# A change to a kernel

A Trainium2 kernel in raw Bass. Each change is traced through the code before it is run; then its result is given, and at the end why.

## The inputs

From the reference program:

~~~python
kernel_name = 'mk_vit_tower_d4_tok_img1024_r4_1d1927'
~~~

The reference program's inputs, by name, type and shape:

~~~text
x: float32 [16, 3, 96, 96]
L0_tok_cls_token: float32 [1, 1, 256]
L0_tok_cls_pos_embedding: float32 [1, 1, 256]
L0_tok_ln1_g: float32 [768]
L0_tok_ln1_b: float32 [768]
L0_tok_W: float32 [768, 256]
L0_tok_bias: float32 [256]
L0_tok_ln2_g: float32 [256]
L0_tok_ln2_b: float32 [256]
L0_attn_Wq: float32 [256, 256]
L0_attn_bq: float32 [256]
L0_attn_Wk: float32 [256, 256]
L0_attn_bk: float32 [256]
L0_attn_Wv: float32 [256, 256]
L0_attn_bv: float32 [256]
L0_attn_Wo: float32 [256, 256]
L0_attn_bo: float32 [256]
L0_attn_Weq: float32 [256, 256]
L0_attn_beq: float32 [256]
L0_attn_Wek: float32 [256, 256]
L0_attn_bek: float32 [256]
L0_attn_amp_w: float32 [16, 256]
L0_attn_amp_b: float32 [16]
L0_attn_ph_w: float32 [16, 256]
L0_attn_ph_b: float32 [16]
L0_attn_mix_w: float32 [16, 16, 16]
L0_attn_mix_b: float32 [16, 16]
L0_attn_ln_g: float32 [256]
L0_attn_ln_b: float32 [256]
L0_ffn_router_weight: float32 [16, 256]
L0_ffn_router_bias: float32 [16]
L0_ffn_gate_up_proj: float32 [16, 256, 512]
L0_ffn_gate_up_bias: float32 [16, 512]
L0_ffn_down_proj: float32 [16, 256, 256]
L0_ffn_down_bias: float32 [16, 256]
L1_attn_wq: float32 [2, 256, 128]
L1_attn_wk: float32 [2, 256, 128]
L1_attn_wv: float32 [2, 256, 128]
L1_attn_wo: float32 [2, 128, 256]
L1_ffn_Wr: float32 [256, 8]
L1_ffn_W1: float32 [8, 256, 352]
L1_ffn_W2: float32 [8, 256, 352]
L1_ffn_W3: float32 [8, 352, 256]
L2_attn_Wq: float32 [256, 256]
L2_attn_bq: float32 [256]
L2_attn_Wk: float32 [256, 256]
L2_attn_bk: float32 [256]
L2_attn_Wv: float32 [256, 256]
L2_attn_bv: float32 [256]
L2_attn_Wo: float32 [256, 256]
L2_attn_bo: float32 [256]
L2_ffn_w_ln1: float32 [256]
L2_ffn_w_ln2: float32 [256]
L2_ffn_W_kvd: float32 [256, 64]
L2_ffn_W_qd: float32 [256, 64]
L2_ffn_W_ku: float32 [64, 128]
L2_ffn_W_qu: float32 [64, 128]
L2_ffn_W_vu: float32 [64, 256]
L2_ffn_W_ropeq: float32 [64, 128]
L2_ffn_W_ropek: float32 [256, 128]
L2_ffn_W_o: float32 [256, 256]
L2_ffn_Wg_s: float32 [256, 256]
L2_ffn_Wu_s: float32 [256, 256]
L2_ffn_Wd_s: float32 [256, 256]
L2_ffn_Wg_r: float32 [7, 256, 256]
L2_ffn_Wu_r: float32 [7, 256, 256]
L2_ffn_Wd_r: float32 [7, 256, 256]
L2_ffn_W_router: float32 [256, 7]
L2_ffn_routing_bias: float32 [7]
L3_attn_in_proj_weight: float32 [768, 256]
L3_attn_in_proj_bias: float32 [768]
L3_attn_out_proj_weight: float32 [256, 256]
L3_attn_out_proj_bias: float32 [256]
L3_ffn_router_w: float32 [8, 256]
L3_ffn_w1: float32 [8, 256, 1024]
L3_ffn_w2: float32 [8, 1024, 256]
~~~

## The kernel

This version passes the check below. Parts that the changes do not touch are left out, as marked.

~~~python
from contextlib import ExitStack
import numpy as np
import concourse.bass as bass
from concourse import mybir
F32 = mybir.dt.float32
F32R = mybir.dt.float32r
U32 = mybir.dt.uint32
ALU = mybir.AluOpType
ACT = mybir.ActivationFunctionType
AX = mybir.AxisListType
P = 128
IMAGES, SEQ, D = 16, 37, 256
# ... lines 13 to 20 left out
KT = D // P
# ... lines 22 to 30 left out
L1_E, L1_HID, L1_PAD = 8, 352, 384
L2_E = 8
L3_E, L3_FF, L3_TOP = 8, 1024, 2
CHUNK = TOKENS * L3_TOP // L3_E
# ... lines 35 to 42 left out
WEIGHTS = {
# ... lines 44 to 46 left out
    "l1": [(n, KT * D) for n in ("l1_q", "l1_k", "l1_v", "l1_o")] + [("l1_router", KT * L1_E)],
    "l2": [(n, KT * D) for n in ("l2_q", "l2_k", "l2_v", "l2_o")],
# ... lines 49 to 54 left out
LATER_AT, LATER_COLS = offsets(WEIGHTS["l2"] + WEIGHTS["mla"])
# ... lines 56 to 63 left out
ROW_AT, ROW_COLS = offsets([
# ... lines 65 to 145 left out
def ordered(eng, sem, start=0):
# ... lines 147 to 169 left out
def build(nc, a, out):
    with ExitStack() as ctx:
        names = set()
        retired = []
        def sb(name, shape, dt=F32, where=ctx):
            return where.enter_context(nc.sbuf_tensor(name, shape, dt))
        def sem(name, where=None):
            assert name not in names
            names.add(name)
            if where is None:
                return ctx.enter_context(nc.semaphore(name))
            retired.append(nc.alloc_semaphore(name))
            return retired[-1]
# ... lines 183 to 189 left out
        row_sb = sb("row_sb", [P, ROW_COLS])
# ... lines 191 to 202 left out
        def row(name, n=None):
            at, width = ROW_AT[name]
            return row_sb[:, at:at + (n or width)]
        def const(name):
            at, width = CONST_AT[name]
            return const_sb[:, at:at + width]
# ... lines 209 to 218 left out
        def group_stats(dve, link, signal, wait, bufs, src, tiles, s_var, rms=False, parts=1):
# ... lines 220 to 341 left out
        def tokens():
            with ExitStack() as st:
# ... lines 344 to 369 left out
                with nc.Block() as block:
                    @block.sync
                    def _(sp):
# ... lines 373 to 379 left out
                        sp.dma_start(row_sb[:, FIRST_ROW:], a["rows"][:, FIRST_ROW:]
# ... lines 381 to 384 left out
                    def _(act):
# ... lines 386 to 390 left out
                        for t in range(TILES):
                            patches(act, t, t % 2 == 1)
                            if t == 2:
                                act.dma_start(rows3[2:3, :], a["rows"][:, ROW_AT["tok_b"][0]:ROW_AT["tok_b"][0] + D])\
                                    .then_inc(s_tokb, 16)
                                act.dma_start(row_sb[:, 0:FIRST_ROW],
# ... lines 397 to 755 left out
        def project(tag, layer, jobs, v_terms, v_bias=None, v_tm=None, pads=(), between=None, prepare=None, then=None, layers=(), made=True):
# ... lines 757 to 760 left out
            RING = 4
# ... lines 762 to 765 left out
            with ExitStack() as st:
# ... lines 767 to 772 left out
                s_unit, s_v, s_vout, s_vd, s_pads, s_t, s_sum = (
                    sem(f"{tag}_{n}", st) for n in ("unit", "v", "vout", "vd", "pads", "t", "sum"))
# ... lines 775 to 1365 left out
        def tiled_experts(tag, w_in, E, top, widths, router, bias=None, clipped=False, down_b=None,
                          dense=None, source=None, then=None, after=None):
            NT = (TOKENS * top + E * (P - 1)) // P
            RING, ROWS, YS = 4, 4, 3
            S, first = (0, 0) if dense is None else (TILES, 1)
            source = xn if source is None else source
            MT, H = len(widths), sum(widths)
# ... lines 1373 to 1377 left out
            full = [m for m in range(MT) if widths[m] == P]
            parts = [(P, 0, len(full) * P)] + [(widths[m], m * P, (m + 1) * P) for m in range(MT) if widths[m] < P]
            NP = len(parts)
            y_rows = nc.dram_tensor(f"{tag}_y_scratch", [NT * P + top * PADDED, D], F32).ap()
            with ExitStack() as st:
# ... lines 1383 to 1395 left out
                if dense is None:
                    down_w, s_dw, down_ready = sb(f"{tag}_down_w", [P, E, MT * D], where=st), sem(f"{tag}_dw", st), 16
# ... lines 1398 to 1416 left out
                xg_tm = sb(f"{tag}_xg_tm", [P, ROWS, D], where=st)
                xg_fm = sb(f"{tag}_xg_fm", [P, 2, KT, P], where=st)
                gate_sb = sb(f"{tag}_gate_sb", [P, 2, MT * P], where=st)
                hid = sb(f"{tag}_hid", [P, 2, MT * P], where=st)
                y_tm = sb(f"{tag}_y_tm", [P, YS, D], where=st)
# ... lines 1422 to 1425 left out
                up_sb = sb(f"{tag}_up_sb", [P, 2, MT * P], where=st) if clipped else None
# ... lines 1427 to 1439 left out
                s_xt, s_xfm, s_gate, s_up, s_silu, s_hid, s_down, s_ytm, s_add, s_diag, s_sum = (
                    sem(f"{tag}_{n}", st) for n in ("xt", "xfm", "gate", "up", "silu", "hid", "down", "ytm", "add", "diag", "sum"))
# ... lines 1442 to 1445 left out
                s_x = [sem(f"{tag}_x{u}", st) for u in range(ROWS)]
                s_y = [sem(f"{tag}_y{u}", st) for u in range(YS)]
                s_back = [sem(f"{tag}_back{t}", st) for t in range(TILES)]
                vector, gpsimd, tensor, scalar = norm_parts(h, xn, follow=values_of(after, value_terms(f"{after}_v")))
# ... lines 1450 to 1454 left out
                def bring_back(eng, tiles):
                    for u in range(YS):
                        eng.wait_ge(s_y[u], 16 * len(range(u, NT, YS)))
# ... lines 1458 to 1460 left out
                with nc.Block() as block:
                    @block.sync
                    def _(sp):
                        sp.dma_start(x_dram.rearrange("(t p) d -> p t d", p=P), source[:, :, :]).then_inc(s_xd, 16)
                        if dense is None:
                            sp.dma_start(down_w[:, :, :],
                                         a[w_in][:, :, width:width + MT * D].rearrange("e p n -> p e n"))\
                                .then_inc(s_dw, 16)
                        sp.wait_ge(s_expert, 1)
                        for n in range(NT):
                            if n >= RING:
                                if clipped:
                                    sp.wait_ge(s_least, MT * (n - RING + 1))
                                    sp.wait_ge(s_upb, MT * (n - RING + 1))
# ... lines 1475 to 1486 left out
                    def _(pool):
# ... lines 1488 to 1506 left out
                        def gather(n):
                            pool.indirect_dma_start(xg_tm[:, n % ROWS, :], None, x_dram,
                                                    bass.IndirectOffsetOnAxis(ap=rows_u[:, n, 0:1], axis=0))\
                                .then_inc(s_x[n % ROWS], 16)
                        for n in range(ROWS):
                            gather(n)
                        pool.wait_ge(s_to, 1)
                        for n in range(NT + 2):
                            if n + ROWS < NT:
                                pool.wait_ge(s_xt, n + 1)
                                gather(n + ROWS)
                            if n >= 2:
                                e = n - 2
                                pool.wait_ge(s_ytm, S + e + 1)
                                pool.indirect_dma_start(y_rows, bass.IndirectOffsetOnAxis(ap=rows_u[:, e, 1:2], axis=0),
                                                        y_tm[:, e % YS, :], None).then_inc(s_y[e % YS], 16)
# ... lines 1523 to 1525 left out
                    def _(pe):
# ... lines 1527 to 1565 left out
                        def turn(n):
                            pe.wait_ge(s_x[n % ROWS], 16 * (n // ROWS + 1))
                            if n >= 2:
                                pe.wait_ge(s_xfm, x_steps * (n - 1))
                            for k in range(KT):
                                mm = pe.transpose(ps[:, 2 + n % 2, k * P:(k + 1) * P],
                                                  xg_tm[:, n % ROWS, k * P:(k + 1) * P], ident)
# ... lines 1573 to 1585 left out
                        for n in range(S + NT + 1):
# ... lines 1587 to 1589 left out
                            elif r < NT:
# ... lines 1591 to 1593 left out
                                w_n, x_n = ring[:, r % RING, :], xg_fm[:, r % 2, :, :]
                            if r < NT:
                                for which, s_made in ((0, s_gate), (1, s_up)):
                                    if n >= 1:
                                        if clipped:
                                            pe.wait_ge(s_upb if which else s_least, MT * n)
                                        else:
                                            pe.wait_ge(s_hid if which else s_silu, NP * n)
                                    for m in range(MT):
# ... lines 1603 to 1616 left out
                            if n >= 1:
# ... lines 1618 to 1621 left out
                                for m in range(MT):
# ... lines 1623 to 1627 left out
                                    mm = pe.matmul(ps[:, 4 + e % 2, 0:D], hid[0:widths[m], e % 2, m * P:(m + 1) * P],
                                                   own, start=(m == 0), stop=(m == MT - 1))
# ... lines 1630 to 1646 left out
                    def _(act):
# ... lines 1648 to 1661 left out
                        def copy_x(n):
# ... lines 1663 to 1665 left out
                            if dense is None:
                                act.activation(xg_fm[:, n % 2, :, :].rearrange("p k r -> p (k r)"),
                                               ps[:, 2 + n % 2, 0:KT * P], ACT.Copy).then_inc(s_xfm, 1)
                                return
                            for k in range(KT):
                                act.activation(xg_fm[:, n % 2, k, :], ps[:, 2 + n % 2, k * P:(k + 1) * P], ACT.Copy,
# ... lines 1672 to 1674 left out
                        for n in range(S + NT + 1):
# ... lines 1676 to 1678 left out
                            if n < NT and clipped:
                                act.wait_ge(s_least, MT * (n + 1))
# ... lines 1681 to 1685 left out
                                for m in range(MT):
                                    c = bias_at + MT + m
# ... lines 1688 to 1700 left out
                            if n >= 1:
# ... lines 1702 to 1705 left out
                                else:
                                    slot, turn = (e - S) % YS, (e - S) // YS
# ... lines 1708 to 1716 left out
                    def _(dve):
# ... lines 1718 to 1754 left out
                        def hidden(n):
# ... lines 1756 to 1759 left out
                            for rows, c0, c1 in parts:
                                dve.tensor_tensor(hid[0:rows, n % 2, c0:c1], ps[0:rows, 1, c0:c1],
# ... lines 1762 to 1880 left out
                        for n in range(NT):
                            if clipped:
# ... lines 1883 to 1885 left out
                                for m in range(MT):
# ... lines 1887 to 1890 left out
                                dve.wait_ge(s_upb, MT * (n + 1))
# ... lines 1892 to 1897 left out
                                dve.scalar_tensor_tensor(out=hid[:, n % 2, :], in0=up_sb[:, n % 2, :], scalar=1.0,
# ... lines 1899 to 1933 left out
        def column_experts(tag, held, w_in, E, top, H, R, gu_by, dn_by, after, ahead=()):
            G = P // R
            NS = -(-((TOKENS * top + E * (R - 1)) // R) // G)
            NT = NS * G
            ROWS, YS = 4, 3
            MT = -(-H // P)
            GU = 2 * KT * H
            CE = E + E % 2
            ROUND = float(3 * 2 ** 22)
            steps = -(-TOKENS // R)
            w_all, s_all, all_ready = held
            y_rows = nc.dram_tensor(f"{tag}_y_scratch", [NS * P + top * PADDED, D], F32).ap()
            with ExitStack() as st:
                lg = sb(f"{tag}_lg", [P, TILES, E], where=st)
                red = sb(f"{tag}_red", [P, TILES], where=st)
                probs = sb(f"{tag}_probs", [P, TILES, E], where=st)
                tables = sb(f"{tag}_tables", [P, 2, P], F32R, where=st)
                chosen = sb(f"{tag}_chosen", [P, TILES + 1, CE], F32R, where=st)
                pick = sb(f"{tag}_pick", [P, top, TILES, E], where=st)
                picked = sb(f"{tag}_picked", [P, top, TILES, E], where=st)
                over = sb(f"{tag}_over", [P, E, steps], where=st)
                upto = sb(f"{tag}_upto", [P, E, E], where=st)
                count, ends, starts = (sb(f"{tag}_{n}", [P, E], where=st) for n in ("count", "ends", "starts"))
                past = sb(f"{tag}_past", [NT, E], where=st)
                number = sb(f"{tag}_number", [NT, 1], where=st)
                tile_e = sb(f"{tag}_tile_e", [NT, 1], U32, where=st)
                at_e = sb(f"{tag}_at_e", [P, TILES, E], where=st)
                at = sb(f"{tag}_at", [P, top * TILES], where=st)
                nearest = sb(f"{tag}_nearest", [P, top * TILES], where=st)
                slot_of = sb(f"{tag}_slot_of", [P, top * TILES], where=st)
                row_of = sb(f"{tag}_row_of", [P, top * TILES], where=st)
                hits = sb(f"{tag}_hits", [P, top, TILES, P], F32R, where=st)
                room = w_sb[:, FIRST_COLS:FIRST_COLS + top * TILES * P]
                diag = room.rearrange("p (n r) -> p n r", r=P)
                in_slot = sb(f"{tag}_in_slot", [P, top * TILES, NS], where=st)
                marks = sb(f"{tag}_marks", [P, top * TILES, 2, NS], F32R, where=st)
                sums = sb(f"{tag}_sums", [P, 2, NS], where=st)
                spare = sb(f"{tag}_spare", [P, NS], where=st)
                to_row = sb(f"{tag}_to_row", [P, NS], where=st)
                rows_u = sb(f"{tag}_rows_u", [P, NS, 2], U32, where=st)
# ... lines 1974 to 1984 stand in the diff
                (s_chain, s_raw, s_exp, s_tables, s_zero, s_pad, s_chosen, s_cnt, s_expert, s_in, s_marks,
                 s_hits, s_sums, s_rows, s_to, s_xd) = (
                    sem(f"{tag}_r{n}", st) for n in ("chain", "raw", "exp", "tables", "zero", "pad", "chosen", "cnt",
                                                     "expert", "in", "marks", "hits", "sums", "rows", "to", "xd"))
# ... lines 1989 to 1995 stand in the diff
                s_back = [sem(f"{tag}_back{t}", st) for t in range(TILES)]
                vector, gpsimd, tensor, scalar = norm_parts(h, xn, follow=values_of(after, value_terms(f"{after}_v")))
                real = [P if t < TILES - 1 else LAST for t in range(TILES)]
                pairs = [(i, t) for i in range(top) for t in range(TILES)]
                unit = {"dve": 1, "act": 1, "pool": 1, "sp": 16}
                mine = {who: ([c + 1 for c, w in enumerate(gu_by) if w == who],
                              [c + 1 for c, w in enumerate(dn_by) if w == who]) for who in unit}
                def gate_at(n):
                    return ps[:, 2 * (n % 2), 0:H]
                def up_at(n):
                    return ps[:, 2 * (n % 2) + 1, 0:H]
                def held_by(eng, n, c):
                    return eng.value_load(tile_e[n * G + c:n * G + c + 1, 0:1], min_val=0, max_val=E - 1)
                def whole(e, c0, c1):
                    return w_all[:, bass.ds(e, 1), c0:c1].rearrange("p e n -> p (e n)")
                def bring_back(eng, tiles):
                    for u in range(YS):
                        eng.wait_ge(s_y[u], 16 * len(range(u, NS, YS)))
                    src = y_rows[NS * P:, :].rearrange("(i t p) d -> p i t d", i=top, p=P)
                    for t in tiles:
                        eng.dma_start(back[0:real[t], :, t, :], src[0:real[t], :, t, :]).then_inc(s_back[t], 16)
                with nc.Block() as block:
                    @block.sync
                    def _(sp):
                        sp.dma_start(x_dram.rearrange("(t p) d -> p t d", p=P), xn[:, :, :]).then_inc(s_xd, 16)
                        for name in ahead:
                            load(sp, name)
                        sp.wait_ge(s_expert, 1)
                        for n in range(NS if mine["sp"][0] else 0):
                            if n >= 2:
                                sp.wait_ge(s_up, n - 1)
                            for c in mine["sp"][0]:
# ... lines 2028 to 2034 stand in the diff
                        pool.memset(chosen[:, TILES, :].bitcast(F32), 0.0).then_inc(s_zero, 1)
                        if MT * P > H:
                            pool.memset(hid[:, :, H:], 0.0).then_inc(s_pad, 1)
                        pool.wait_ge(s_in, 1)
                        tokens_4 = spread(const("token_no").rearrange("p (t i) -> p t i", i=2)[:, :, 0],
                                          "p (a t o) -> p a t o", [P, top, TILES, NS], a=1, o=1)
                        marks_5 = marks[:, :, :, :].rearrange("p (i t) c n -> p i t c n", i=top)
                        in_4 = in_slot[:, :, :].rearrange("p (i t) n -> p i t n", i=top)
                        pool.tensor_tensor(marks_5[:, :, :, 0, :], in_4, tokens_4, ALU.mult).then_inc(s_marks, 1)
                        pool.wait_ge(s_xd, 16)
                        pool.wait_ge(s_rows, 1)
                        def gather(n):
                            pool.indirect_dma_start(xg_tm[:, n % ROWS, :], None, x_dram,
                                                    bass.IndirectOffsetOnAxis(ap=rows_u[:, n, 0:1], axis=0))\
                                .then_inc(s_x[n % ROWS], 16)
                        for n in range(ROWS):
                            gather(n)
                        pool.wait_ge(s_to, 1)
                        for n in range(NS + 2):
                            if n + ROWS < NS:
                                pool.wait_ge(s_xt, n + 1)
                                gather(n + ROWS)
                            if n >= 2:
                                e = n - 2
                                pool.wait_ge(s_ytm, e + 1)
                                pool.indirect_dma_start(y_rows, bass.IndirectOffsetOnAxis(ap=rows_u[:, e, 1:2], axis=0),
                                                        y_tm[:, e % YS, :], None).then_inc(s_y[e % YS], 16)
                        pool.drain()
                        gpsimd(pool)
                    @block.tensor
                    def _(pe):
                        def count_chosen():
                            pe.wait_ge(s_tables, 2)
                            pe.wait_ge(s_zero, 1)
                            pe.wait_ge(s_chosen, 1)
                            flat = chosen[:, :, :].rearrange("p t e -> p (t e)")
                            wide = (TILES + 1) * CE
                            pe.matmul(ps[:, 6, 0:wide], tables[:, 0, :], flat, start=True, stop=False)
                            for j in range(1, TILES + 1):
                                mm = pe.matmul(ps[:, 6, j * CE:wide], tables[:, 1, :], flat[:, 0:wide - j * CE],
                                               start=False, stop=(j == TILES))
                            mm.then_inc(s_cnt, 1)
                        def list_rows():
                            pe.wait_ge(s_marks, 1 + top)
                            for j, (i, t) in enumerate(pairs):
                                pe.wait_ge(s_hits, i + 1)
                                mm = pe.matmul(ps[:, 7, 0:2 * NS], hits[0:real[t], i, t, :],
                                               marks[0:real[t], j, :, :].rearrange("p c n -> p (c n)"),
                                               start=(j == 0), stop=(j == len(pairs) - 1))
                            mm.then_inc(s_sums, 1)
                        def turn(n):
                            pe.wait_ge(s_x[n % ROWS], 16 * (n // ROWS + 1))
                            for k in range(KT):
                                mm = pe.transpose(ps[:, 4, (n % 2) * D + k * P:(n % 2) * D + (k + 1) * P],
                                                  xg_tm[:, n % ROWS, k * P:(k + 1) * P], ident)
                            mm.then_inc(s_xt, 1)
                        stay_awake(pe, 12)
                        count_chosen()
                        stay_awake(pe, 16)
                        list_rows()
                        stay_awake(pe, 10)
                        turn(0)
                        pe.wait_ge(s_expert, 1)
                        pe.wait_ge(s_all, all_ready)
                        whose = []
                        for n in range(NS + 2):
                            if n < NS:
# ... lines 2102 to 2108 stand in the diff
                                    for k in range(KT):
                                        c0 = (which * KT + k) * H
                                        for c in range(G):
                                            mm = pe.matmul(to[c * R:(c + 1) * R, :], xg_fm[:, n % 2, k, c * R:(c + 1) * R],
                                                           own_gu[:, c - 1, n % 2, c0:c0 + H] if c
                                                           else whole(whose[n], c0, c0 + H),
                                                           start=(k == 0), stop=(k == KT - 1))
                                    mm.then_inc(s_made, 1)
                            if 0 <= n - 1 < NS:
                                e = n - 1
                                pe.wait_ge(s_hid, e + 1)
                                if e >= 1:
                                    pe.wait_ge(s_hfm, e)
                                elif MT * P > H:
                                    pe.wait_ge(s_pad, 1)
                                for m in range(MT):
                                    mm = pe.transpose(ps[:, 5, m * P:(m + 1) * P], hid[:, e % 2, m * P:(m + 1) * P], ident)
                                mm.then_inc(s_ht, 1)
                            if n + 1 < NS:
                                turn(n + 1)
                            if n >= 2:
                                e = n - 2
                                pe.wait_ge(s_hfm, e + 1)
                                for c in range(1, G):
                                    pe.wait_ge(s_dn[c], unit[dn_by[c - 1]] * (e + 1))
                                if e >= 2:
                                    pe.wait_ge(s_ytm, e - 1)
                                for m in range(MT):
                                    for c in range(G):
                                        mm = pe.matmul(ps[c * R:(c + 1) * R, 6 + e % 2, 0:D],
                                                       hid_fm[:, e % 2, m * P + c * R:m * P + (c + 1) * R],
                                                       own_dn[:, c - 1, e % 2, m * D:(m + 1) * D] if c
                                                       else whole(whose[e], GU + m * D, GU + (m + 1) * D),
                                                       start=(m == 0), stop=(m == MT - 1))
                                mm.then_inc(s_down, 1)
                        stay_awake(pe, 28)
                        pe.wait_ge(s_ytm, NS)
                        pe.wait_ge(s_diag, len(pairs))
                        for t in range(TILES):
                            pe.wait_ge(s_back[t], 16)
# ... lines 2149 to 2156 left out
                    def _(act):
# ... lines 2158 to 2167 left out
                        def copy_x(n):
# ... lines 2169 to 2171 left out
                            act.activation(xg_fm[:, n % 2, :, :].rearrange("p k r -> p (k r)"),
# ... lines 2173 to 2177 left out
                        for n in range(NS + 2):
# ... lines 2179 to 2183 left out
                            if 0 <= n - 1 < NS:
# ... lines 2185 to 2188 left out
                                act.activation(hid_fm[:, e % 2, :], ps[:, 5, 0:MT * P], ACT.Copy).then_inc(s_hfm, 1)
                            if n + 1 < NS:
                                copy_x(n + 1)
                            if n >= 2:
                                e = n - 2
                                act.wait_ge(s_down, e + 1)
                                if e >= YS:
                                    act.wait_ge(s_y[e % YS], 16 * (e // YS))
                                act.activation(y_tm[:, e % YS, :], ps[:, 6 + e % 2, 0:D], ACT.Copy).then_inc(s_ytm, 1)
                            for c in (mine["act"][1] if n < NS else ()):
                                whose = held_by(act, n, c)
                                act.activation(own_dn[:, c - 1, n % 2, :], whole(whose, GU, GU + MT * D), ACT.Copy)\
# ... lines 2201 to 2204 left out
                    def _(dve):
# ... lines 2206 to 2233 left out
                        signal(dve.tensor_reduce(number[:, :], past[:, :], AX.X, ALU.add))
                        link(dve.scalar_tensor_tensor(out=at_e[:, :, :],
                                                      in0=spread(starts[:, :], "p (o e) -> p o e", [P, TILES, E], o=1),
                                                      scalar=float(R), in1=before, op0=ALU.mult, op1=ALU.add))
                        dve.tensor_scalar(tile_e[:, :], number[:, :], float(E - 1), None, ALU.min).then_inc(s_expert, 1)
                        link(dve.tensor_tensor(picked[:, :, :, :], pick[:, :, :, :],
                                               spread(at_e[:, :, :], "p (a t) e -> p a t e", [P, top, TILES, E], a=1),
                                               ALU.mult))
                        link(dve.tensor_reduce(at[:, :].rearrange("p (i t) -> p i t", i=top), picked[:, :, :, :], AX.X,
                                               ALU.add))
                        link(dve.tensor_scalar(nearest[:, :], at[:, :], 1.0 / P, 0.5 - 0.5 / P, ALU.mult, ALU.subtract))
                        link(dve.tensor_scalar(nearest[:, :], nearest[:, :], ROUND, None, ALU.add))
                        link(dve.tensor_scalar(slot_of[:, :], nearest[:, :], ROUND, None, ALU.subtract))
                        shape = [P, top * TILES, NS]
                        dve.tensor_tensor(in_slot[:, :, :], spread(slot_of[:, :], "p (n o) -> p n o", shape, o=1),
                                          spread(const("tile_no")[:, 0:NS], "p (a n) -> p a n", shape, a=1),
                                          ALU.is_equal).then_inc(s_in, 1)
                        link(dve.scalar_tensor_tensor(out=row_of[:, :], in0=slot_of[:, :], scalar=-float(P),
                                                      in1=at[:, :], op0=ALU.mult, op1=ALU.add))
                        shape = [P, TILES, P]
                        for i in range(top):
                            own = row_of[:, i * TILES:(i + 1) * TILES]
                            dve.tensor_tensor(hits[:, i, :, :],
                                              spread(const("within")[:, 0:P], "p (a r) -> p a r", shape, a=1),
                                              spread(own, "p (t o) -> p t o", shape, o=1), ALU.is_equal)\
                                .then_inc(s_hits, 1)
                        link(dve.tensor_reduce(red[:, :], score, AX.X, ALU.max))
                        link(dve.tensor_tensor(probs[:, :, :], score, red3, ALU.subtract))
                        dve.sem_inc(s_raw, 1)
                        dve.wait_ge(s_sums, 1)
                        sums_ps = ps[:, 7, 0:2 * NS].rearrange("p (c n) -> p c n", c=2)
                        dve.tensor_copy(rows_u[:, :, 0], sums_ps[:, 0, :]).then_inc(s_rows, 1)
                        link(dve.tensor_copy(sums[:, :, :], sums_ps))
                        signal(dve.scalar_tensor_tensor(out=to_row[:, :], in0=sums[:, 1, :], scalar=0.0,
                                                        in1=spare[:, :], op0=ALU.is_equal, op1=ALU.mult))
                        link(dve.scalar_tensor_tensor(out=sums[:, 0, :], in0=sums[:, 1, :], scalar=float(PADDED),
                                                      in1=sums[:, 0, :], op0=ALU.mult, op1=ALU.add))
                        dve.scalar_tensor_tensor(out=rows_u[:, :, 1], in0=sums[:, 0, :], scalar=float(NS * P - PADDED),
                                                 in1=to_row[:, :], op0=ALU.add, op1=ALU.add).then_inc(s_to, 1)
                        experts = {}
# ... lines 2274 to 2280 stand in the diff
                                    dve.wait_ge(s_down, n - 1)
                                whose = experts[n, c] if (n, c) in experts else held_by(dve, n, c)
                                dve.tensor_copy(own_dn[:, c - 1, n % 2, :], whole(whose, GU, GU + MT * D))\
                                    .then_inc(s_dn[c], 1)
                        dve.wait_ge(s_expert, 1)
                        dve.wait_ge(s_all, all_ready)
                        copy_gu(0)
                        copy_gu(1)
                        dve.wait_ge(s_exp, 1)
                        link(dve.tensor_reduce(red[:, :], probs[:, :, :], AX.X, ALU.add))
                        link(dve.reciprocal(red[:, :], red[:, :]))
                        link(dve.tensor_tensor(probs[:, :, :], probs[:, :, :], red3, ALU.mult))
                        link(dve.tensor_tensor(picked[:, :, :, :], pick[:, :, :, :],
                                               spread(probs[:, :, :], "p (a t) e -> p a t e", [P, top, TILES, E], a=1),
                                               ALU.mult))
                        link(dve.tensor_reduce(share[:, :, :], picked[:, :, :, :], AX.X, ALU.add))
                        for n in range(NS):
                            dve.wait_ge(s_up, n + 1)
                            dve.wait_ge(s_silu, n + 1)
                            if n >= 2:
                                dve.wait_ge(s_ht, n - 1)
                            dve.tensor_tensor(hid[:, n % 2, 0:H], up_at(n), gate_sb[:, n % 2, :], ALU.mult).then_inc(s_hid, 1)
                            if n + 2 < NS:
                                copy_gu(n + 2)
                            copy_dn(n)
                            if n < len(pairs):
                                dve.tensor_scalar(diag[:, n, :], ident, share[:, n // TILES, n % TILES:n % TILES + 1], None,
                                                  ALU.mult).then_inc(s_diag, 1)
                        def ready(dve, g):
                            dve.wait_ge(s_sum, g + 1)
                            for t in range(*GROUPS[g]):
                                x = h[0:real[t], t, :]
                                signal(dve.tensor_tensor(x, ps[0:real[t], 4 + t // 2, (t % 2) * D:(t % 2 + 1) * D], x,
                                                         ALU.add))
                            wait()
                        vector(dve, ready)
        def chunked_experts():
            E, top = L3_E, L3_TOP
            RING, ROWS = 4, 4
            ROUND = float(3 * 2 ** 22)
            base = list(fetched)
            width = KT * L3_FF + L3_FF // P * D
            MT = L3_FF // P
# ... lines 2324 to 2328 left out
            with ExitStack() as st:
# ... lines 2330 to 2350 left out
                xp_tm = sb("l3_xp_tm", [HCH, ROWS, 2, D], where=st)
                xp_fm = sb("l3_xp_fm", [P, 2, KT, CHUNK], where=st)
                hid = sb("l3_hid", [P, 2, MT, CHUNK], where=st)
# ... lines 2354 to 2360 left out
                s_x = [sem(f"l3c_x{u}", st) for u in range(ROWS)]
                s_y = [sem(f"l3c_y{u}", st) for u in range(2)]
                s_xt, s_xfm, s_up, s_hid, s_down, s_yfm, s_yt, s_ytm = (
                    sem(f"l3c_{n}", st) for n in ("xt", "xfm", "up", "hid", "down", "yfm", "yt", "ytm"))
# ... lines 2365 to 2381 left out
                with nc.Block() as block:
# ... lines 2383 to 2395 left out
                    def _(pe):
# ... lines 2397 to 2418 left out
                        for n in range(E + 2):
                            if 1 <= n <= E:
# ... lines 2421 to 2424 left out
                                for j in range(MT // 2):
# ... lines 2426 to 2434 left out
                            if n < E:
                                pe.wait_ge(s_x[n % ROWS], 32 * (n // ROWS + 1))
                                if n >= 1:
                                    pe.wait_ge(s_xfm, n)
                                for k in range(KT):
                                    for q in (1, 0):
                                        c = k * CHUNK + HALVES[q]
                                        mm = pe.transpose(ps[:, 0, c:c + HCH], xp_tm[:, n % ROWS, q, k * P:(k + 1) * P],
# ... lines 2443 to 2454 left out
                            if 1 <= n <= E:
                                e = n - 1
                                w = w_slot(e)[0]
                                for m in range(KT):
                                    if e >= 1:
                                        pe.wait_ge(s_yfm, 2 * (e - 1) + m + 1)
                                    for k in range(MT):
# ... lines 2462 to 2464 left out
                                        mm = pe.matmul(ps[:, 5 + m, 0:CHUNK], w[:, at_w:at_w + P],
                                                       hid[:, e % 2, k, :], start=(k == 0), stop=(k == MT - 1))
# ... lines 2467 to 2476 left out
                    def _(act):
# ... lines 2478 to 2482 left out
                        for e in range(E):
                            for j in range(MT // 2):
# ... lines 2485 to 2487 left out
                                act.activation(hid[:, e % 2, 2 * j:2 * j + 2, :].rearrange("p i c -> p (i c)"),
# ... lines 2489 to 2587 left out
                    def _(pool):
# ... lines 2589 to 2599 left out
                        def bring(n):
                            for q in range(2):
                                if n == 0:
                                    pool.wait_ge(s_rows, q + 1)
                                pool.indirect_dma_start(
                                    xp_tm[:, n % ROWS, q, :], None, x_dram,
                                    bass.IndirectOffsetOnAxis(ap=rows_u[:, 0, q, n:n + 1], axis=0))\
                                    .then_inc(s_x[n % ROWS], 16)
                        for n in range(ROWS):
                            bring(n)
                        pool.wait_ge(s_to, 2)
                        for n in range(E + 2):
                            if n + ROWS < E:
                                pool.wait_ge(s_xt, n + 1)
                                bring(n + ROWS)
# ... lines 2615 to 2629 left out
            sp.dma_start(down_l2[0], a["l2_experts"][1:, :, down_at:l0_width].rearrange("e p n -> p e n"))\
                .then_inc(s_w[1], 16)
        def fetch_l3(sp):
            for u in range(2):
                fetch(sp, "l3_experts", l3_width, u, u)
        tokens()
        with ExitStack() as st:
            q_fm, eq_fm, ek_fm = (sb(f"l0_{n}", [P, KT, Q_COLS], where=st) for n in ("q_fm", "eq_fm", "ek_fm"))
            k_fm = sb("l0_k_fm", [P, KT, PADDED], where=st)
            placed = placed_values("l0a", st)
            with ExitStack() as st2:
                v_fm = sb("l0_v_fm", [P, KT, PADDED], where=st2)
                v_tm = sb("l0_v_tm", [P, TILES, D], where=st2)
                mixing = mix_values(st2, v_fm, v_tm)
                project("l0p", "l0", plain("l0_v", v_fm, "l0_bv") + plain("l0_q", q_fm, "l0_bq")
                        + plain("l0_k", k_fm, "l0_bk") + plain("l0_eq", eq_fm, "l0_beq")
                        + plain("l0_ek", ek_fm, "l0_bek"), value_terms("l0_v"), row("l0_bv"), v_tm,
                        pads=(q_fm[:, :, TOKENS:], eq_fm[:, :, TOKENS:], ek_fm[:, :, TOKENS:], v_fm[:, :, TOKENS:]), between=mixing,
                        prepare=placed[3])
            ctx_fm = sb("l0_ctx_fm", [P, KT, PADDED], where=st)
            attend("l0a", placed, range(HEADS), ctx_fm, q_fm, k_fm, eq_fm, ek_fm, mask=const("decay"), scale=0.25)
            project_out("l0o", ctx_fm, "l0_o", row("l0_bo"), xn, (h, xn, False, None, logits_of(weight("l0_router"))), affine=(row("l0_ln_g"), row("l0_ln_b")))
        at = WEIGHT_AT["l0_down_b"][0]
        tiled_experts("l0e", "l0_experts", L0_E, L0_TOP, (P, P), weight("l0_router"), row("l0_rb"), clipped=True,
                      down_b=w_sb[0:L0_E, at:at + D], after="l1")
        recycle()
        with ExitStack() as st1:
            l1_w = sb("l1_w", [P, L1_E, 2 * KT * L1_HID + L1_PAD // P * D], where=st1)
            s_l1w = sem("l1_w", st1)
            def bring_l1(sp):
                by_image(sp, v_img, 1, (s_vimg,), ((0, IMAGES),))
                sp.dma_start(l1_w[:, :, :], a["l1_experts"].rearrange("e p n -> p e n")).then_inc(s_l1w, 16)
            with ExitStack() as st:
                q_fm, k_fm, ctx_fm = (sb(f"l1_{n}", [P, KT, PADDED], where=st) for n in ("q_fm", "k_fm", "ctx_fm"))
                jobs = []
                for w, dst in (("l1_q", q_fm), ("l1_k", k_fm)):
                    for terms, _, d, _, _, _ in plain(w, dst):
                        jobs.append((terms, "swap", d, None, const("cos1"), const("sin1")))
                v_img, s_vimg = sb("l1_v_img", [P, IMAGES, D], where=st), sem("l1_vimg", st)
                project("l1p", "l1", jobs, value_terms("l1_v"), pads=(q_fm[:, :, TOKENS:], ctx_fm[:, :, TOKENS:]),
# ... lines 2670 to 2676 stand in the diff
        st0 = ExitStack()
        x0n = sb("mla_x0n", [P, TILES, D], where=st0)
        with ExitStack() as st:
            q_fm = sb("l2_q_fm", [P, KT, Q_COLS], where=st)
            k_fm, ctx_fm = (sb(f"l2_{n}", [P, KT, PADDED], where=st) for n in ("k_fm", "ctx_fm"))
            placed = placed_values("l2a", st)
            project("l2p", "l2", plain("l2_q", q_fm, "l2_bq") + plain("l2_k", k_fm, "l2_bk"), value_terms("l2_v"),
                    row("l2_bv"), pads=(q_fm[:, :, TOKENS:],), prepare=placed[3],
                    then=lambda sp: placed[4](sp, range(6)), layers=("l3",))
            attend("l2a", placed, range(6, HEADS), ctx_fm, q_fm, k_fm, mask=const("sparse"), mask_op=ALU.mult, scale=0.25,
                   then=fetch_l2)
            project_out("l2o", ctx_fm, "l2_o", row("l2_bo"), h, (xn, x0n, True, "w_ln1", latents_of(weight("mla_lat"))), to=xn)
        with ExitStack() as st:
            lat = sb("mla_lat_fm", [P, PADDED], where=st)
            q_fm = sb("mla_q_fm", [P, KT, Q_COLS], where=st)
            k_fm, ctx_fm = (sb(f"mla_{n}", [P, KT, PADDED], where=st) for n in ("k_fm", "ctx_fm"))
            placed = placed_values("mlaa", st)
            latents("mlal", lat)
            one = {n: weight(f"mla_{n}", 1)[:, 0, :] for n in ("q", "qrot", "k_lat", "v")}
            jobs = []
            for m in range(KT):
                f = slice(m * P, (m + 1) * P)
                jobs.append(([(one["q"][:, f], lat)], [(one["qrot"][:, f], lat)], q_fm[:, m, :], None,
                             const("cos2"), const("sin2")))
                jobs.append(([(one["k_lat"][:, f], lat)] + [(weight("mla_k")[:, k, f], x_fm[:, k, :]) for k in range(KT)],
                             [(weight("mla_krot")[:, k, f], x_fm[:, k, :]) for k in range(KT)], k_fm[:, m, :], None,
                             const("cos2"), const("sin2")))
            project("mlap", "mla", jobs, [(one["v"], lat)], pads=(q_fm[:, :, TOKENS:],), prepare=placed[3], made=False,
                    then=lambda sp: placed[4](sp, range(HPT)))
            attend("mlaa", placed, range(HPT, HEADS), ctx_fm, q_fm, k_fm, mask=const("causal"), mask_op=ALU.add, scale=0.25)
            project_out("mlao", ctx_fm, "mla_o", None, xn, (xn, x0n, True, "w_ln2", logits_of(weight("mla_router"))))
        tiled_experts("l2e", "l2_experts", L2_E - 1, 2, (P, P), weight("mla_router"), row("mla_rb", L2_E - 1),
                      dense=(dense_w[0], s_w[0], 16, down_l2[0], s_w[1], 16, xn, "w_ln2"), source=x0n, then=fetch_l3, after="l3")
        fetched[0] += 1
        fetched[1] += 1
        st0.close()
        recycle()
        with ExitStack() as st:
            q_fm = sb("l3_q_fm", [P, KT, Q_COLS], where=st)
# ... lines 2716 to 2733 left out
def layout(i):
# ... lines 2735 to 2806 left out
    def experts(*parts):
# ... lines 2808 to 2811 left out
    pad_in = ((0, 0), (0, L1_PAD - L1_HID), (0, 0))
    def with_shared(shared, routed):
        return np.concatenate([i[f"L2_ffn_{shared}"][None], i[f"L2_ffn_{routed}"]], 0)
    return {
# ... lines 2816 to 2820 left out
        "l0_experts": np.concatenate([
            experts(gu[:, :, :D], gu[:, :, D:]),
            i["L0_ffn_gate_up_bias"].reshape(L0_E, L0_BIASES, P).transpose(0, 2, 1),
            experts(i["L0_ffn_down_proj"])], 2),
        "l1_experts": experts(i["L1_ffn_W2"], i["L1_ffn_W1"], np.pad(i["L1_ffn_W3"], pad_in)),
        "l2_experts": experts(with_shared("Wg_s", "Wg_r"), with_shared("Wu_s", "Wu_r"), with_shared("Wd_s", "Wd_r")),
        "l3_experts": experts(i["L3_ffn_w1"], i["L3_ffn_w2"]),
# ... lines 2828 to 2840 left out
~~~

## The check

Each version is built for the chip and then run in the instruction-level simulator with its race detector on. The run must end, and the outputs must be finite and agree with the reference within bounds. A version can fail by a data race, a semaphore race, a deadlock, NaN or inf, wrong values, a read of memory that it has not written, or a refusal by the build. The simulator fills memory that was never written with NaN and refuses most reads of bytes that still belong to an earlier tile.

## Change 1, to the kernel above

~~~diff
--- before.py
+++ after.py
@@ -1974,11 +1974,11 @@
                 share = sb(f"{tag}_share", [P, top, TILES], where=st)
                 own_gu = sb(f"{tag}_own_gu", [P, G - 1, 2, GU], where=st)
                 own_dn = sb(f"{tag}_own_dn", [P, G - 1, 2, MT * D], where=st)
-                xg_tm = sb(f"{tag}_xg_tm", [P, ROWS, D], where=st)
-                xg_fm = sb(f"{tag}_xg_fm", [P, 2, KT, P], where=st)
+                xg_tm = row_sb[:, YS * D:(YS + ROWS) * D].rearrange("p (u d) -> p u d", d=D)
+                xg_fm = const("pe")[:, 0:2 * KT * P].rearrange("p (u k r) -> p u k r", u=2, k=KT)
                 gate_sb = sb(f"{tag}_gate_sb", [P, 2, H], where=st)
-                hid = sb(f"{tag}_hid", [P, 2, MT * P], where=st)
-                hid_fm = sb(f"{tag}_hid_fm", [P, 2, MT * P], where=st)
+                hid = const("pe")[:, 2 * KT * P:2 * (KT + MT) * P].rearrange("p (u r) -> p u r", u=2)
+                hid_fm = row_sb[:, (YS + ROWS) * D:(YS + ROWS) * D + 2 * MT * P].rearrange("p (u r) -> p u r", u=2)
                 y_tm = row_sb[:, 0:YS * D].rearrange("p (u d) -> p u d", d=D)
                 back = w_all.rearrange("p e n -> p (e n)")[:, 0:top * TILES * D]\
                     .rearrange("p (i t d) -> p i t d", i=top, t=TILES)
@@ -1989,7 +1989,7 @@
                 s_xt, s_xfm, s_gate, s_up, s_silu, s_hid, s_ht, s_hfm, s_down, s_ytm, s_diag, s_sum = (
                     sem(f"{tag}_{n}", st) for n in ("xt", "xfm", "gate", "up", "silu", "hid", "ht", "hfm", "down", "ytm",
                                                     "diag", "sum"))
-                s_gu = [None] + [sem(f"{tag}_gu{c}", st) for c in range(1, G)]
+                s_gu = [None] + [[sem(f"{tag}_gu{c}_{u}", st) for u in range(2)] for c in range(1, G)]
                 s_dn = [None] + [sem(f"{tag}_dn{c}", st) for c in range(1, G)]
                 s_x = [sem(f"{tag}_x{u}", st) for u in range(ROWS)]
                 s_y = [sem(f"{tag}_y{u}", st) for u in range(YS)]
@@ -2028,7 +2028,7 @@
                                 e = held_by(sp, n, c)
                                 sp.dma_start(own_gu[:, c - 1, n % 2, :],
                                              a[w_in][bass.ds(e, 1), :, 0:GU].rearrange("e p n -> p (e n)"))\
-                                    .then_inc(s_gu[c], 16)
+                                    .then_inc(s_gu[c][n % 2], 16)
                         bring_back(sp, range(0, TILES, 2))
                     @block.gpsimd
                     def _(pool):
@@ -2102,7 +2102,7 @@
                                 whose.append(held_by(pe, n, 0))
                                 pe.wait_ge(s_xfm, n + 1)
                                 for c in range(1, G):
-                                    pe.wait_ge(s_gu[c], unit[gu_by[c - 1]] * (n + 1))
+                                    pe.wait_ge(s_gu[c][n % 2], unit[gu_by[c - 1]] * (n // 2 + 1))
                                 for which, to, s_made, s_free in ((0, gate_at(n), s_gate, s_silu), (1, up_at(n), s_up, s_hid)):
                                     if n >= 2:
                                         pe.wait_ge(s_free, n - 1)
@@ -2274,7 +2274,8 @@
                         def copy_gu(n):
                             for c in mine["dve"][0]:
                                 experts[n, c] = held_by(dve, n, c)
-                                dve.tensor_copy(own_gu[:, c - 1, n % 2, :], whole(experts[n, c], 0, GU)).then_inc(s_gu[c], 1)
+                                dve.tensor_copy(own_gu[:, c - 1, n % 2, :], whole(experts[n, c], 0, GU))\
+                                    .then_inc(s_gu[c][n % 2], 1)
                         def copy_dn(n):
                             for c in mine["dve"][1]:
                                 if n >= 2:
@@ -2670,7 +2671,7 @@
                         then=bring_l1)
                 attend_wide((v_img, s_vimg), ctx_fm, q_fm, k_fm, 1.0 / P)
                 project_out("l1o", ctx_fm, "l1_o", None, h, (h, xn, False, None, logits_of(weight("l1_router"))))
-            column_experts("l1e", (l1_w, s_l1w, 16), "l1_experts", L1_E, 2, L1_HID, 64, ('dve',), ('dve',), after="l2",
+            column_experts("l1e", (l1_w, s_l1w, 16), "l1_experts", L1_E, 2, L1_HID, 32, ('dve', 'dve', 'sp'), ('dve', 'dve', 'act'), after="l2",
                            ahead=("l2", "mla"))
         recycle()
         hold_expert_w()
~~~

### Trace

1. Hunks in order.
   - Buffers: `xg_tm` becomes a view of `row_sb` columns 768 to 1792, and `hid_fm` of columns 1792 to 2560. `xg_fm` becomes columns 0 to 512 of `const("pe")`, and `hid` columns 512 to 1280.
   - `s_gu[c]` becomes two semaphores per c, indexed by parity.
   - The SP DMA, the PE wait and the DVE copy use `s_gu[c][n % 2]`.
   - The call changes R from 64 to 32, with `gu_by` dve, dve, sp and `dn_by` dve, dve, act.

2. Shapes. TOKENS = 16·37 = 592, so TILES = 5 and PADDED = 640 (LAST = 80). G = 128/32 = 4. (1184 + 8·31)//32 = 44, so NS = 11 and NT = 44; before, they were 13 and 26. MT = 3, GU = 1408, steps = 19. At most 44 blocks of 32 rows can be needed, because the sum of the rounded-up counts is at most 1184 + 248 = 1432 rows in multiples of 32. So 11·128 = 1408 rows suffice. `tile_e` has 44 partitions, and the largest index is 10·4 + 3 = 43. `tile_no[:, 0:NS]` shrinks to 11. The code that fills `over` and `past` is left out, so whether its constants reach 19 steps is not seen.

3. Views inside their parents. Is `const("pe")` wide enough? 2·(2+3)·128 = 1280 = TILES·D, which is what a position table over five token tiles would hold; its declaration is left out. `y_tm` ends at 3·256 = 768 where `xg_tm` begins; `xg_tm` ends at 1792 where `hid_fm` begins and runs 768 columns to 2560. Inside `pe`, `xg_fm` ends at 512 where `hid` begins. None overlaps another. `spread(const("within")...)`, `token_no` and `tile_no` are other const names with other columns.

4. Do the overlays destroy rows read later? `row("l2_bv")`, `row("l2_bo")` and `row("mla_rb")` are read after l1. `ROW_AT` is left out, so their columns cannot be placed; 768 columns were already given up. The rows printed as used before l1 include `tok_b`, `l0_bv`, `l0_bo`, `l0_ln_g`, `l0_ln_b` and `l0_rb`. This stays an unseen point, and nothing printed shows damage. The readers of "pe" are likewise in left-out lines.

5. Contents of the overlaid bytes. `hid` columns 352 to 384 are zeroed by `pool.memset(hid[:, :, H:], 0.0).then_inc(s_pad, 1)`, and PE waits for `s_pad` at e = 0. DVE writes columns 0 to 352 before `s_hid`. ACT writes all 384 columns of `hid_fm` before `s_hfm`. Gathers fill every row of a slot of `xg_tm`, and `copy_x` fills a whole slot of `xg_fm`. No old row or position value enters a product. Earlier uses of these bytes lie in earlier blocks.

6. SP path, newly active for c = 3. n = 0 writes slot 0 and adds 16 to `s_gu[3][0]`; n = 1 writes slot 1 and adds 16 to `s_gu[3][1]`. n = 2 first waits `s_up` ≥ 1, so up(0) has finished reading slot 0; the sum on the even semaphore then goes to 32. PE waits 16·(n//2 + 1): 16, 16, 32, 32, and at n = 10, 96. Even trips 0 to 10 are six DMAs, total 96. Can two DMAs be in flight on one semaphore? DMA n is issued after up(n−2), and PE waited for DMA n−2 before that. No. The Trainium skill, under why a DMA increments by 16, warns that two in-flight DMAs sharing a semaphore can fill each other's count; the parity split removes that. The source is DRAM `a[w_in]`, [128, 1408] on both sides, and columns 0 to GU are the gate and up weights.

7. DVE path, c = 1 and 2. `copy_gu(0)` and `copy_gu(1)` put 1 on each parity. In trip n, `copy_gu(n + 2)` follows `dve.wait_ge(s_up, n + 1)`, so slot n % 2 has been read. PE's threshold n//2 + 1 matches: at n = 10 the even semaphore has 6. The last copy is at trip 8, for n = 10. `experts[n, c]` holds 22 loaded values in place of 13; the size of the register file is not printed, which leaves a small build risk.

8. Down weights. DVE `copy_dn(n)` waits `s_down` ≥ n − 1 per c, so down(n−2) has read the slot. ACT, c = 3: in trip n it first waits `s_down` ≥ n − 1 (e + 1 with e = n − 2), then copies slot n % 2 and increments `s_dn[3]`. PE waits e + 1 on each. Trips 0 to 10 give 11. Each `s_dn[c]` has one incrementer on one engine.

9. Is ACT's first `held_by(act, 0, 3)` ordered after `tile_e` and `w_all`? ACT's opening lines and its gate wait are left out. Printed: PE waits for `s_expert` and `s_all` before gate(0), and ACT must read gate(0) before `s_silu`. If that read waits for `s_gate`, as the data needs, the later load follows both. No printed line contradicts it.

10. Deadlock. PE trip n: gate/up(n), transpose of hid(n−1), turn(n+1), down(n−2). down(n−2) needs `s_dn` n − 1: DVE made that in its trip n − 2, ACT in its trip n − 2. ACT trip n − 2 needs down(n−4), which PE did in trip n − 2. DVE `copy_dn(n)` waits for down(n−2) while PE, in trip n, needs only hid(n−1), already made. Gate(n+1) needs `copy_gu(n+1)`, done in DVE trip n − 1. At the end PE trips 11 and 12 do down(9) and down(10), and ACT trips 11 and 12 evacuate them. In its loop SP waits only for `s_up`, then reaches `bring_back`, whose counts use NS. No cycle.

11. PSUM with four columns of the array. `to[c * R:(c + 1) * R, :]` starts at partitions 0, 32, 64, 96. The Trainium skill, in the PSUM page, makes a first matmul clear bits per bank and written 32-partition quadrant, and calls groups in different quadrants independent. With k outside and c inside, each quadrant sees start at k = 0 and stop at k = 1 undisturbed. The down products into bank 6 + e % 2 behave alike. Stationary operands are 32 columns over the full 128 partitions, so all share the row tile.

12. `back` overwrites the start of `w_all`. SP issues it after all `s_y`; those follow every `s_ytm`, so every down, so every `s_dn` and `s_gu` copy out of `w_all`. ACT's new reads are covered by PE's wait on `s_dn[3]`.

13. Slots. gather(n + 4) follows `s_xt` n + 1, meaning turn(n) has read the slot. The scatter of e uses `y_tm` slot e % 3; ACT waits `16 * (e // YS)` before reuse. `16 * len(range(u, NS, YS))` gives 64, 64, 48 for 11 trips. Consistent.

14. Space and semaphores. `own_gu` grows 11264 to 33792 bytes, `own_dn` 6144 to 18432; the four overlaid tiles free 4096 + 2048 + 3072 + 3072 = 12288. `over` gains 288. Net growth is about 22.5 KiB per partition; the fixed allocations are left out, so no total forms. Seven more semaphores are allocated, with distinct names.

15. Weighing. Every printed ordering closes. The riskiest new access is the SP DMA into `own_gu[:, 2, n % 2, :]`, closed by `sp.wait_ge(s_up, n - 1)` together with the parity semaphores. What remains is unseen: space, row columns past 768 needed later, and the 19-step constants. The overlay of "pe" fitting exactly 1280 columns speaks for a consistent layout. The forecast is a pass.

Verdict before the run: it passes the check (chance of passing: 68 in 100).

### Result

The version passed the check. It also gave the right result on a Trainium2 chip.

## Why change 1 passed

A near version failed with a semaphore race:

~~~text
SemaphoreRace: PE (I-13488) waits for semaphore $179 l1e_gu3 >= 16, which can be met by SP (I-5464) (incremented it to 16) and also by SP (I-5478) (incremented it to 32): on hardware the wait may pass after either.
~~~

From that version to this one:

~~~diff
--- before.py
+++ after.py
@@ -1990,5 +1990,5 @@
                     sem(f"{tag}_{n}", st) for n in ("xt", "xfm", "gate", "up", "silu", "hid", "ht", "hfm", "down", "ytm",
                                                     "diag", "sum"))
-                s_gu = [None] + [sem(f"{tag}_gu{c}", st) for c in range(1, G)]
+                s_gu = [None] + [[sem(f"{tag}_gu{c}_{u}", st) for u in range(2)] for c in range(1, G)]
                 s_dn = [None] + [sem(f"{tag}_dn{c}", st) for c in range(1, G)]
                 s_x = [sem(f"{tag}_x{u}", st) for u in range(ROWS)]
@@ -2029,5 +2029,5 @@
                                 sp.dma_start(own_gu[:, c - 1, n % 2, :],
                                              a[w_in][bass.ds(e, 1), :, 0:GU].rearrange("e p n -> p (e n)"))\
-                                    .then_inc(s_gu[c], 16)
+                                    .then_inc(s_gu[c][n % 2], 16)
                         bring_back(sp, range(0, TILES, 2))
                     @block.gpsimd
@@ -2103,5 +2103,5 @@
                                 pe.wait_ge(s_xfm, n + 1)
                                 for c in range(1, G):
-                                    pe.wait_ge(s_gu[c], unit[gu_by[c - 1]] * (n + 1))
+                                    pe.wait_ge(s_gu[c][n % 2], unit[gu_by[c - 1]] * (n // 2 + 1))
                                 for which, to, s_made, s_free in ((0, gate_at(n), s_gate, s_silu), (1, up_at(n), s_up, s_hid)):
                                     if n >= 2:
@@ -2275,5 +2275,6 @@
                             for c in mine["dve"][0]:
                                 experts[n, c] = held_by(dve, n, c)
-                                dve.tensor_copy(own_gu[:, c - 1, n % 2, :], whole(experts[n, c], 0, GU)).then_inc(s_gu[c], 1)
+                                dve.tensor_copy(own_gu[:, c - 1, n % 2, :], whole(experts[n, c], 0, GU))\
+                                    .then_inc(s_gu[c][n % 2], 1)
                         def copy_dn(n):
                             for c in mine["dve"][1]:
~~~

The place most likely to break was the newly active SP load of `own_gu[:, c - 1, n % 2, :]` for c = 3. SP waits only `if n >= 2:`, so the loads for n = 0 and n = 1 are issued with nothing ordering the first's completion before the second's increments.

In the near version both used `.then_inc(s_gu[c], 16)`. PE's first wait, `l1e_gu3 >= 16`, could then be met by SP (I-5464), reaching 16, or be credited to SP (I-5478), reaching 32. That is the message. The DMA skill page gives the chip's rule: up to 16 engines each post +1 independently, so two DMAs in flight on one semaphore can fill each other's count and the wait can pass before the first load has landed.

Here `.then_inc(s_gu[c][n % 2], 16)` puts n = 0 and n = 1 on different semaphores. Two loads of one parity never overlap: load n waits `sp.wait_ge(s_up, n - 1)`, that is, for up(n−2), and PE issues up(n−2) only after its own wait for load n−2. PE's threshold `unit[gu_by[c - 1]] * (n // 2 + 1)` gives 16, 16, 32, 32, up to 96 at n = 10, matching six even loads.

The trace in hindsight. The forecast was right. Step 6 decided it: it asked whether two DMAs could share a semaphore and closed it with the parity split, PE's earlier wait and `s_up`. Step 10's "PE, in trip n, needs only hid(n−1), already made" is too narrow: PE's trip n also needs `s_gu` for n and, for down(n−2), `s_hfm` and `s_dn`. The needed copies precede, so no cycle follows. Step 14's net growth of "about 22.5 KiB" is false: `own_gu` and `own_dn` grow by 34816 bytes and the overlaid tiles free 12288, which leaves 22528 bytes, or 22 KiB. The 288 bytes that `over` gains equal what the tiles sized by NS lose as NS falls from 13 to 11. The pass settles, for the simulator, the doubts left open in steps 2, 3, 4, 9 and 14, which rested on left-out lines. The chip result was also right.

To carry over. When an expert's weights move from an engine copy to DMAs into two alternating slots, check whether two loads can be in flight on one semaphore; one semaphore per slot, with reuse of the slot waiting for its last reader, closes it.
